# A change to a kernel

A Trainium2 kernel in Tile. Each change is traced through the code before it is run; then its result is given, and at the end why.

## The reference

~~~python
import numpy as np
import jax
import jax.numpy as jnp
def _softmax(x, axis=-1):
    return jax.nn.softmax(x, axis=axis)
def _gelu(x):
    return jax.nn.gelu(x, approximate=True)
def _silu(x):
    return jax.nn.silu(x)
def _sigmoid(x):
    return jax.nn.sigmoid(x)
def _layernorm(x, axis=-1, eps=1e-05):
    m = jnp.mean(x, axis=axis, keepdims=True)
    v = jnp.var(x, axis=axis, keepdims=True)
    return (x - m) / jnp.sqrt(v + eps)
def _scatter_add(tgt, idx, src, axis=0):
    return tgt.at[idx].add(src)
def _segment_sum(src, seg, n):
    return jax.ops.segment_sum(src, seg, n)
kernel_name = 'mk_xattn_ffn_d1_seqx_r8_feebc7'
def setup_inputs(seed: int=0):
    np.random.seed(seed)
    _w = jnp.asarray
    def _rec_inputs():
        import jax
        import jax.numpy as jnp
        _rk = jax.random.key(seed)
        x = 7.22e-05 + 1 * jax.random.normal(jax.random.fold_in(_rk, 1), (64, 128, 128), jnp.float32)
        _lenS = 128 - jax.random.randint(jax.random.fold_in(_rk, 7), (64,), 0, max(1, 128 // 4) + 1, jnp.int32)
        _lenS2 = 77 - jax.random.randint(jax.random.fold_in(_rk, 8), (64,), 0, max(1, 77 // 4) + 1, jnp.int32)
        _ctx_768P = jax.random.normal(jax.random.fold_in(_rk, 11), (64, 16, 96), jnp.float32)
        _ctx_768c = jax.random.dirichlet(jax.random.fold_in(_rk, 511), 0.3 * jnp.ones((16,), jnp.float32), (64, 77))
        _ctx_768t = jnp.einsum('bsk,bkd->bsd', _ctx_768c, _ctx_768P)
        _ctx_768t = _ctx_768t * jax.lax.rsqrt(jnp.mean(jnp.square(_ctx_768t)) + 1e-12) * 0.953939
        ctx_768 = -7.36909e-05 + 0.999899 * (_ctx_768t + 0.3 * jax.random.normal(jax.random.fold_in(_rk, 611), (64, 77, 96), jnp.float32))
        return (x, ctx_768)
    x, ctx_768 = _rec_inputs()
    def _L0_xattn_setup():
        import jax, jax.numpy as jnp
        import numpy as np
        NUM_HEADS = 16
        HEAD_DIM = 64
        INNER = NUM_HEADS * HEAD_DIM
        QUERY_DIM = 128
        CONTEXT_DIM = 96
        SCALE = HEAD_DIM ** (-0.5)
        key = jax.random.key(seed)
        ks = jax.random.split(key, 6)
        B, NQ, NKV = (8, 128, 256)
        query = jax.random.normal(ks[0], (B, NQ, QUERY_DIM), dtype=jnp.float32)
        context = jax.random.normal(ks[1], (B, NKV, CONTEXT_DIM), dtype=jnp.float32)
        w_q = jax.random.normal(ks[2], (QUERY_DIM, INNER), dtype=jnp.float32) * QUERY_DIM ** (-0.5)
        w_kv = jax.random.normal(ks[3], (CONTEXT_DIM, 2 * INNER), dtype=jnp.float32) * CONTEXT_DIM ** (-0.5)
        w_out = jax.random.normal(ks[4], (INNER, QUERY_DIM), dtype=jnp.float32) * INNER ** (-0.5)
        b_out = jax.random.normal(ks[5], (QUERY_DIM,), dtype=jnp.float32) * 0.01
        return {'query': query, 'context': context, 'w_q': w_q, 'w_kv': w_kv, 'w_out': w_out, 'b_out': b_out}
    _L0_xattn_all = _L0_xattn_setup()
    _L0_xattn_in = {k: v for k, v in _L0_xattn_all.items() if k in ('w_q', 'w_kv', 'w_out', 'b_out')}
    del _L0_xattn_all
    def _L0_ffn_setup():
        import jax, jax.numpy as jnp
        import numpy as np
        H = 128
        I = 176
        E = 8
        TOPK = 2
        ROUTING_SCALE = 1.0
        W_STD = 0.02
        key = jax.random.key(seed)
        ks = jax.random.split(key, 8)
        x = jax.random.normal(ks[0], (2, 128, H), dtype=jnp.float32)
        router_w = jax.random.normal(ks[1], (E, H), dtype=jnp.float32) * W_STD
        w1 = jax.random.normal(ks[2], (E, I, H), dtype=jnp.float32) * W_STD
        w2 = jax.random.normal(ks[3], (E, H, I), dtype=jnp.float32) * W_STD
        w3 = jax.random.normal(ks[4], (E, I, H), dtype=jnp.float32) * W_STD
        sw1 = jax.random.normal(ks[5], (I, H), dtype=jnp.float32) * W_STD
        sw2 = jax.random.normal(ks[6], (H, I), dtype=jnp.float32) * W_STD
        sw3 = jax.random.normal(ks[7], (I, H), dtype=jnp.float32) * W_STD
        return {'x': x, 'router_w': router_w, 'w1': w1, 'w2': w2, 'w3': w3, 'sw1': sw1, 'sw2': sw2, 'sw3': sw3}
    _L0_ffn_all = _L0_ffn_setup()
    _L0_ffn_in = {k: v for k, v in _L0_ffn_all.items() if k in ('router_w', 'w1', 'w2', 'w3', 'sw1', 'sw2', 'sw3')}
    del _L0_ffn_all
    return {'x': x, 'ctx_768': ctx_768, 'L0_xattn_w_q': _L0_xattn_in['w_q'], 'L0_xattn_w_kv': _L0_xattn_in['w_kv'], 'L0_xattn_w_out': _L0_xattn_in['w_out'], 'L0_xattn_b_out': _L0_xattn_in['b_out'], 'L0_ffn_router_w': _L0_ffn_in['router_w'], 'L0_ffn_w1': _L0_ffn_in['w1'], 'L0_ffn_w2': _L0_ffn_in['w2'], 'L0_ffn_w3': _L0_ffn_in['w3'], 'L0_ffn_sw1': _L0_ffn_in['sw1'], 'L0_ffn_sw2': _L0_ffn_in['sw2'], 'L0_ffn_sw3': _L0_ffn_in['sw3']}
def reference(x, ctx_768, L0_xattn_w_q, L0_xattn_w_kv, L0_xattn_w_out, L0_xattn_b_out, L0_ffn_router_w, L0_ffn_w1, L0_ffn_w2, L0_ffn_w3, L0_ffn_sw1, L0_ffn_sw2, L0_ffn_sw3):
    import jax
    import jax.numpy as jnp
    def _L0_xattn_ref(query, context, w_q, w_kv, w_out, b_out):
        import jax, jax.numpy as jnp
        import numpy as np
        NUM_HEADS = 16
        HEAD_DIM = 64
        INNER = NUM_HEADS * HEAD_DIM
        QUERY_DIM = 128
        CONTEXT_DIM = 96
        SCALE = HEAD_DIM ** (-0.5)
        B, NQ, _ = query.shape
        NKV = context.shape[1]
        q = query @ w_q
        kv = context @ w_kv
        k, v = jnp.split(kv, 2, axis=-1)
        q = q.reshape(B, NQ, NUM_HEADS, HEAD_DIM).transpose(0, 2, 1, 3)
        k = k.reshape(B, NKV, NUM_HEADS, HEAD_DIM).transpose(0, 2, 1, 3)
        v = v.reshape(B, NKV, NUM_HEADS, HEAD_DIM).transpose(0, 2, 1, 3)
        scores = jnp.einsum('bhqd,bhkd->bhqk', q, k) * SCALE
        attn = jax.nn.softmax(scores, axis=-1)
        out = jnp.einsum('bhqk,bhkd->bhqd', attn, v)
        out = out.transpose(0, 2, 1, 3).reshape(B, NQ, INNER)
        return out @ w_out + b_out
    def _L0_ffn_ref(x, router_w, w1, w2, w3, sw1, sw2, sw3):
        import jax, jax.numpy as jnp
        import numpy as np
        H = 128
        I = 176
        E = 8
        TOPK = 2
        ROUTING_SCALE = 1.0
        W_STD = 0.02
        B, S, _ = x.shape
        x2 = x.reshape(-1, H)
        T = x2.shape[0]
        logits = x2 @ router_w.T
        scores = jax.nn.softmax(logits, axis=-1)
        _, idx = jax.lax.top_k(scores, TOPK)
        rw = jax.lax.stop_gradient(jnp.take_along_axis(logits, idx, axis=-1))
        rw = rw * ROUTING_SCALE
        gate = jnp.zeros((T, E), dtype=x2.dtype)
        gate = gate.at[jnp.arange(T)[:, None], idx].add(rw)
        moe_out = jnp.zeros_like(x2)
        for e in range(E):
            h = jax.nn.silu(x2 @ w1[e].T) * (x2 @ w3[e].T)
            y = h @ w2[e].T
            moe_out = moe_out + gate[:, e:e + 1] * y
        sh = jax.nn.silu(x2 @ sw1.T) * (x2 @ sw3.T)
        moe_out = moe_out + sh @ sw2.T
        return moe_out.reshape(B, S, H)
    x = x + _L0_xattn_ref(_layernorm(x, axis=-1), ctx_768, L0_xattn_w_q, L0_xattn_w_kv, L0_xattn_w_out, L0_xattn_b_out)
    x = x + _L0_ffn_ref(_layernorm(x, axis=-1), L0_ffn_router_w, L0_ffn_w1, L0_ffn_w2, L0_ffn_w3, L0_ffn_sw1, L0_ffn_sw2, L0_ffn_sw3)
    return x
_drawn_inputs = setup_inputs
def setup_inputs(seed=0):
    import zlib
    import numpy as np
    out = dict(_drawn_inputs(seed))
    spreads = {}
    factors = {'L0_xattn_b_out': 5.546,
     'L0_ffn_router_w': 8.0,
     'L0_ffn_w1': 8.0,
     'L0_ffn_w2': 8.0,
     'L0_ffn_w3': 8.0,
     'L0_ffn_sw1': 8.0,
     'L0_ffn_sw2': 8.0,
     'L0_ffn_sw3': 8.0}
    for name, (base, spread) in spreads.items():
        noise = np.random.default_rng([zlib.crc32(name.encode()), seed]).standard_normal(out[name].shape)
        drawn = base * np.exp(spread * noise) if base else spread * noise
        out[name] = jnp.asarray(drawn.astype(out[name].dtype))
    for name, factor in factors.items():
        out[name] = (out[name] * factor).astype(out[name].dtype)
    return out
~~~

## The kernel

This version passes the check below. Lines that stand in the diff are not repeated here, as marked.

~~~python
# ... lines 1 to 10 stand in the diff
B, NQ, D = 64, 128, 128
NKV, DC = 77, 96
KP = 96
NH, HD = 16, 64
INNER = NH * HD
NT = NH * KP // 128
# ... lines 17 to 30 stand in the diff
def xattn_moe_kernel(
    ctx: ExitStack,
    tc: tile.TileContext,
    x: bass.AP,
    ctxT: bass.AP,
    wqT: bass.AP,
    wkT: bass.AP,
    wvT: bass.AP,
# ... lines 39 to 57 stand in the diff
    ident = const.tile([128, 128], F32, name="ident")
    make_identity(nc, ident)
    mhalf = const.tile([128, G], F32, name="mhalf")
    nc.gpsimd.memset(mhalf, -0.5)
# ... lines 62 to 81 stand in the diff
        cT = grp.tile([DC, G, KP], F32, tag="cT", name=f"cT_{g}", bufs=3)
        nc.sync.dma_start(out=cT, in_=ctxT[:, g * G : (g + 1) * G, :])
        return xg, cT
    ats = []
    for i in range(NAT):
# ... lines 87 to 129 stand in the diff
            for k in range(4):
                h = 4 * q + k
                nc.tensor.matmul(pw[:, k * D : (k + 1) * D], left[:, h, :], right[:, h, :], start=True, stop=True)
            to = dst[:, 4 * q : 4 * q + 4, :].rearrange("p h d -> p (h d)")
            if q % 2 == 0:
# ... lines 135 to 144 stand in the diff
        for h in range(NH):
            pk = bank(f"pk_{g}_{h}")
            nc.tensor.matmul(
                pk[:, :TK].rearrange("p (b k) -> p b k", k=NKV),
                wkq_sb[:, h, :],
                cT[:, :, :NKV],
                start=True,
                stop=True,
            )
            if h % 2 == 0:
                nc.scalar.copy(kx[:, h, :], pk[:, :TK])
# ... lines 156 to 167 stand in the diff
            ts, ks = slice(b * NQ, (b + 1) * NQ), slice(b * NKV, (b + 1) * NKV)
            ps = ps_s.tile([128, 2, 512], F32, tag="s", name=f"ps_{n}")
            for r in range(2):
                h = 8 * t + 4 * r
                nc.tensor.matmul(
                    ps[:, r, : 4 * NKV].rearrange("p (j k) -> p j k", k=NKV),
                    xnT[:, ts],
                    kx[:, h : h + 4, ks],
                    start=True,
                    stop=True,
                )
            sc = ps[:, :, : 4 * NKV].rearrange("p r (j k) -> p r j k", k=NKV)
            mx = small.tile([128, 2, 4], F32, tag="mx", name=f"mx_{n}")
            nc.vector.tensor_reduce(mx, sc, AX.X, ALU.max)
            full = ats[(2 * (g * G + b) + t) % NAT]
            at = full.rearrange("p (r j) k -> p r j k", r=2)[:, :, :, :NKV]
            nc.vector.tensor_tensor(at, sc, over_keys(mx), ALU.subtract)
            nc.scalar.activation(at, at, AF.Exp, scale=SCALE)
            sm = small.tile([128, 2, 4], F32, tag="sm", name=f"sm_{n}")
            nc.vector.tensor_reduce(sm, at, AX.X, ALU.add)
            ri = small.tile([128, 2, 4], F32, tag="ri", name=f"ri_{n}")
            nc.vector.reciprocal(ri, sm)
            nc.gpsimd.tensor_tensor(at, at, over_keys(ri), ALU.mult)
            return full
        def values(b):
            vo = bat.tile([128, NT, D], F32, tag="vo", name=f"vo_{g}_{b}", bufs=3)
            for i in range(3):
                pv = bank(f"pv_{g}_{b}_{i}")
                for r in range(4):
                    h, k = divmod(4 * i + r, 3)
                    nc.tensor.matmul(
                        pv[r * 32 : (r + 1) * 32],
                        cT[:, b, 32 * k : 32 * (k + 1)],
                        wvo_sb[:, h::4, :],
                        start=True,
                        stop=True,
                    )
                dst = vo[:, i::3, :]
                src = pv.rearrange("p (m d) -> p m d", d=D)
                if i == 1:
                    nc.vector.tensor_copy(dst, src)
                else:
                    nc.scalar.copy(dst, src)
            aT = bat.tile([128, NT, NQ], F32, tag="aT", name=f"aT_{g}_{b}", bufs=3)
            return vo, aT
        def transposed(b, t, at):
            n = f"{g}_{b}_{t}"
            aT = held[b][1]
            keys = at.rearrange("p h k -> p (h k)")
            for i, m in enumerate((4, 2)):
                pa = bank(f"pa_{n}_{i}")
                for j in range(m):
                    c = 512 * i + 128 * j
                    nc.tensor.transpose(pa[:, j * NQ : (j + 1) * NQ], keys[:, c : c + 128], ident)
                dst = aT[:, 6 * t + 4 * i : 6 * t + 4 * i + m, :].rearrange("p m q -> p (m q)")
                if i == 0:
                    nc.scalar.copy(dst, pa)
                else:
                    nc.vector.tensor_copy(dst, pa[:, : m * NQ])
        def project_out(b):
            vo, aT = held[b]
# ... lines 229 to 235 stand in the diff
            if i < len(units):
                b, t = units[i]
                at[i] = scores(b, t)
                if t == 0:
                    held[b] = values(b)
            k = i - AHEAD
            if 0 <= k < len(units):
                transposed(*units[k], at.pop(k))
# ... lines 244 to 254 stand in the diff
            return small.tile([128, G], F32, tag=tag, name=f"{tag}_{g}", bufs=2)
        pl = bank(f"pl_{g}")
        for b in range(G):
            nc.tensor.matmul(
                pl[:, b * E : (b + 1) * E], x2T[:, b * NQ : (b + 1) * NQ], rw_sb, start=True, stop=True
            )
        lg = t3("lg")
        nc.vector.tensor_copy(lg.rearrange("p b e -> p (b e)"), pl[:, : G * E])
# ... lines 263 to 371 stand in the diff
        "wqT": a["L0_xattn_w_q"].T,
        "wkT": a["L0_xattn_w_kv"][:, :INNER].T,
        "wvT": a["L0_xattn_w_kv"][:, INNER:].T,
# ... lines 375 to 385 stand in the diff
    import concourse.bacc as _bacc
    import concourse.tile as _tile
    from concourse.bass_utils import run_bass_kernel_spmd as _run
    nc = _bacc.Bacc("TRN2", target_bir_lowering=False, num_devices=1)
    arrays, args = {}, []
    for name, v in _laid_out(inputs).items():
        v = _np.ascontiguousarray(v)
        arrays[f"in_{name}_dram"] = v
        args.append(nc.dram_tensor(f"in_{name}_dram", v.shape, mybir.dt.from_np(v.dtype), kind="ExternalInput").ap())
    out = nc.dram_tensor("out_0_dram", (B, NQ, D), F32, kind="ExternalOutput").ap()
    with _tile.TileContext(nc) as tc:
        xattn_moe_kernel(tc, *args, out)
    r = _run(nc, [arrays], core_ids=[0])
    return r.results[0]["out_0_dram"]
~~~

## The check

Each version is built for the chip and then run in the instruction-level simulator with its race detector on. The run must end, and the outputs must be finite and agree with the reference within bounds. A version can fail by a data race, a semaphore race, a deadlock, NaN or inf, wrong values, a read of memory that it has not written, or a refusal by the build. The simulator fills memory that was never written with NaN and refuses most reads of bytes that still belong to an earlier tile. Tile gives a tile its slot at its first write; tiles of one tag take their slots in the order in which the code first writes them, while other ready work may be reordered; a deadlock over slots is found when the kernel is built.

## Change 1, to the kernel above

~~~diff
--- before.py
+++ after.py
@@ -1,10 +1,12 @@
-from contextlib import ExitStack
+from contextlib import ExitStack, nullcontext
 import concourse.bass as bass
 import concourse.tile as tile
 from concourse import mybir
 from concourse._compat import with_exitstack
 from concourse.masks import make_identity
 F32 = mybir.dt.float32
+BF16 = mybir.dt.bfloat16
+I32 = mybir.dt.int32
 AF = mybir.ActivationFunctionType
 ALU = mybir.AluOpType
 AX = mybir.AxisListType
@@ -17,14 +19,20 @@
 E, I = 8, 176
 IR = I - 128
 HI = 64 + IR
-NPAIR = E // 2
+W1, W3, WR, W2F, W2R, WALL = 0, 128, 256, 256 + HI, 384 + HI, 512 + HI
 G = 4
 NG = B // G
+SETS = (4, 4, 4, 4)
+QUAD = 4
+def n_quads(n):
+    return -(-(2 * n * G * NQ // 128 + E - 1) // QUAD)
 T = G * NQ
 TK = G * NKV
 EPS = 1e-5
 AHEAD = 2
 NAT = 4
+NHR = 2
+NX1 = 11
 LEAST = 2.0**-126
 SCALE = HD ** -0.5
 @with_exitstack
@@ -39,19 +47,15 @@
     w_out: bass.AP,
     b_out: bass.AP,
     rwT: bass.AP,
-    w13: bass.AP,
-    w2f: bass.AP,
-    w2r: bass.AP,
-    sw13: bass.AP,
-    sw2: bass.AP,
+    wx: bass.AP,
+    wsh: bass.AP,
     out: bass.AP,
 ):
     nc = tc.nc
     PSUM = bass.MemoryType.PSUM
     const = ctx.enter_context(tc.tile_pool(name="const", bufs=1))
     grp = ctx.enter_context(tc.tile_pool(name="grp", bufs=2))
-    bat = ctx.enter_context(tc.tile_pool(name="bat", bufs=2))
-    ffn = ctx.enter_context(tc.tile_pool(name="ffn", bufs=2))
+    dram = ctx.enter_context(tc.tile_pool(name="dram", bufs=1, space=bass.MemoryType.DRAM))
     small = ctx.enter_context(tc.tile_pool(name="small", bufs=3))
     ps_s = ctx.enter_context(tc.tile_pool(name="ps_s", bufs=2, space=PSUM))
     ps_g = ctx.enter_context(tc.tile_pool(name="ps_g", bufs=4, space=PSUM))
@@ -62,20 +66,28 @@
     rank = const.tile([128, G, E], F32, name="rank")
     for e in range(E):
         nc.gpsimd.memset(rank[:, :, e : e + 1], float(E - e))
-    wqT_sb = const.tile([HD, NH, D], F32, name="wqT_sb")
-    wkT_sb = const.tile([HD, NH, DC], F32, name="wkT_sb")
+    most = max(SETS)
+    rows = most * T
+    nb = QUAD * n_quads(most)
+    upto = const.tile([128, E, E], F32, name="upto")
+    nc.gpsimd.memset(upto, 0.0)
+    first_row = const.tile([128, E], F32, name="first_row")
+    for e in range(E):
+        nc.gpsimd.memset(upto[:, e, : e + 1], 1.0)
+        nc.gpsimd.memset(first_row[:, e : e + 1], float(e * rows))
+    block_no = const.tile([128, nb], F32, name="block_no")
+    nc.gpsimd.iota(block_no, [[1, nb]], base=0, channel_multiplier=0, allow_small_or_imprecise_dtypes=True)
+    block_row = const.tile([128, nb], F32, name="block_row")
+    nc.gpsimd.iota(block_row, [[128, nb]], base=0, channel_multiplier=0, allow_small_or_imprecise_dtypes=True)
+    ones = const.tile([128, 128], BF16, name="ones")
+    nc.gpsimd.memset(ones, 1.0)
+    before = const.tile([128, 128], BF16, name="before")
+    nc.gpsimd.affine_select(before, ones, [[1, 128]], ALU.is_gt, 0.0, base=0, channel_multiplier=-1)
     wkq_sb = const.tile([DC, NH, D], F32, name="wkq_sb")
-    wvT_sb = const.tile([HD, NH, DC], F32, name="wvT_sb")
     wvo_sb = const.tile([DC, NH, D], F32, name="wvo_sb")
-    wo_sb = const.tile([HD, NH, D], F32, name="wo_sb")
     bo_sb = const.tile([128, D], F32, name="bo_sb")
     rw_sb = const.tile([D, E], F32, name="rw_sb")
-    w13_sb = const.tile([D, NPAIR, 6, 128], F32, name="w13_sb")
-    w2f_sb = const.tile([128, E, D], F32, name="w2f_sb")
-    w2r_sb = const.tile([HI, NPAIR, 2 * D], F32, name="w2r_sb")
-    sw13_sb = const.tile([D, 2 * I], F32, name="sw13_sb")
-    sw2f_sb = const.tile([128, D], F32, name="sw2f_sb")
-    sw2r_sb = const.tile([IR, D], F32, name="sw2r_sb")
+    wsh_sb = const.tile([128, WALL], F32, name="wsh_sb")
     def load_inputs(g):
         xg = grp.tile([128, G, D], F32, tag="xg", name=f"xg_{g}", bufs=3)
         nc.sync.dma_start(out=xg, in_=x[g * G : (g + 1) * G].rearrange("b t d -> t b d"))
@@ -87,43 +99,8 @@
         a = const.tile([128, 8, KP], F32, name=f"at_{i}")
         nc.gpsimd.memset(a, 0.0)
         ats.append(a)
-    first = load_inputs(0)
-    nc.scalar.dma_start(out=wqT_sb, in_=wqT.rearrange("(h p) d -> p h d", p=HD))
-    nc.gpsimd.dma_start(out=wkT_sb, in_=wkT.rearrange("(h p) d -> p h d", p=HD))
-    nc.gpsimd.dma_start(out=wvT_sb, in_=wvT.rearrange("(h p) d -> p h d", p=HD))
-    nc.scalar.dma_start(out=wo_sb, in_=w_out.rearrange("(h p) d -> p h d", p=HD))
-    nc.scalar.dma_start(out=bo_sb, in_=b_out.rearrange("(o d) -> o d", o=1).broadcast_to([128, D]))
-    nc.gpsimd.dma_start(out=rw_sb, in_=rwT)
-    nc.gpsimd.dma_start(out=w13_sb, in_=w13)
-    nc.gpsimd.dma_start(out=w2f_sb, in_=w2f)
-    nc.gpsimd.dma_start(out=w2r_sb, in_=w2r)
-    nc.gpsimd.dma_start(out=sw13_sb, in_=sw13)
-    nc.gpsimd.dma_start(out=sw2f_sb, in_=sw2[:128])
-    nc.gpsimd.dma_start(out=sw2r_sb, in_=sw2[128:])
     def bank(name, p=128):
         return ps_g.tile([128, 512], F32, tag="g", name=name)[:p]
-    def layernorm_T(src, tag, name):
-        st = small.tile([128, G, 6], F32, tag="st", name=f"st_{name}")
-        mv = small.tile([128, G, 2], F32, tag="mv", name=f"mv_{name}")
-        for b in range(G):
-            nc.vector.bn_stats(st[:, b, :], src[:, b, :])
-        for b in range(G):
-            nc.vector.bn_aggr(mv[:, b, :], st[:, b, :])
-        ve = small.tile([128, G], F32, tag="ve", name=f"ve_{name}")
-        nc.vector.tensor_scalar(ve, mv[:, :, 1], EPS, None, ALU.add)
-        rs = small.tile([128, G], F32, tag="rs", name=f"rs_{name}")
-        nc.gpsimd.tensor_tensor(rs, ve, mhalf, ALU.pow)
-        xn = grp.tile([128, G, D], F32, tag="xn", name=f"xn_{name}")
-        for b in range(G):
-            nc.vector.tensor_scalar(
-                xn[:, b, :], src[:, b, :], mv[:, b, 0:1], rs[:, b : b + 1], ALU.subtract, ALU.mult
-            )
-        pt = bank(f"pxT_{name}")
-        for b in range(G):
-            nc.tensor.transpose(pt[:, b * 128 : (b + 1) * 128], xn[:, b, :], ident)
-        xT = grp.tile([D, T], F32, tag=tag, name=f"{tag}_{name}")
-        nc.scalar.copy(xT, pt)
-        return xT
     def fold_weights(dst, left, right, name):
         for q in range(NH // 4):
             pw = bank(f"{name}_{q}", DC)
@@ -135,10 +112,57 @@
                 nc.scalar.copy(to, pw)
             else:
                 nc.vector.tensor_copy(to, pw)
+    first = load_inputs(0)
+    with tc.tile_pool(name="fold", bufs=1) as fold:
+        wqT_sb = fold.tile([HD, NH, D], F32, name="wqT_sb")
+        wkT_sb = fold.tile([HD, NH, DC], F32, name="wkT_sb")
+        wvT_sb = fold.tile([HD, NH, DC], F32, name="wvT_sb")
+        wo_sb = fold.tile([HD, NH, D], F32, name="wo_sb")
+        nc.scalar.dma_start(out=wqT_sb, in_=wqT.rearrange("(h p) d -> p h d", p=HD))
+        nc.gpsimd.dma_start(out=wkT_sb, in_=wkT.rearrange("(h p) d -> p h d", p=HD))
+        nc.gpsimd.dma_start(out=wvT_sb, in_=wvT.rearrange("(h p) d -> p h d", p=HD))
+        nc.scalar.dma_start(out=wo_sb, in_=w_out.rearrange("(h p) d -> p h d", p=HD))
+        fold_weights(wkq_sb, wkT_sb, wqT_sb, "pwq")
+        fold_weights(wvo_sb, wvT_sb, wo_sb, "pwv")
+    bat = ctx.enter_context(tc.tile_pool(name="bat", bufs=2))
+    ffn = ctx.enter_context(tc.tile_pool(name="ffn", bufs=2))
+    per_set = ctx.enter_context(tc.tile_pool(name="per_set", bufs=3))
+    nc.scalar.dma_start(out=bo_sb, in_=b_out.rearrange("(o d) -> o d", o=1).broadcast_to([128, D]))
+    nc.gpsimd.dma_start(out=rw_sb, in_=rwT)
+    nc.gpsimd.dma_start(out=wsh_sb, in_=wsh)
+    hrs = []
+    for i in range(NHR):
+        h = const.tile([128, T], F32, name=f"hr_{i}")
+        nc.gpsimd.memset(h, 0.0)
+        hrs.append(h)
+    sent = [dram.tile([E * rows + nb * 128, D], F32, name=f"sent_{i}") for i in range(len(SETS))]
+    answers = [dram.tile([QUAD * n_quads(n) * 128, D], F32, name=f"answers_{i}") for i, n in enumerate(SETS)]
+    def layernorm_T(src, tag, name):
+        st = small.tile([128, G, 6], F32, tag="st", name=f"st_{name}")
+        mv = small.tile([128, G, 2], F32, tag="mv", name=f"mv_{name}")
+        for b in range(G):
+            nc.vector.bn_stats(st[:, b, :], src[:, b, :])
+        for b in range(G):
+            nc.vector.bn_aggr(mv[:, b, :], st[:, b, :])
+        ve = small.tile([128, G], F32, tag="ve", name=f"ve_{name}")
+        nc.vector.tensor_scalar(ve, mv[:, :, 1], EPS, None, ALU.add)
+        rs = small.tile([128, G], F32, tag="rs", name=f"rs_{name}")
+        nc.gpsimd.tensor_tensor(rs, ve, mhalf, ALU.pow)
+        xn = grp.tile([128, G, D], F32, tag="xn", name=f"xn_{name}")
+        for b in range(G):
+            nc.vector.tensor_scalar(
+                xn[:, b, :], src[:, b, :], mv[:, b, 0:1], rs[:, b : b + 1], ALU.subtract, ALU.mult
+            )
+        pt = bank(f"pxT_{name}")
+        for b in range(G):
+            nc.tensor.transpose(pt[:, b * 128 : (b + 1) * 128], xn[:, b, :], ident)
+        xT = grp.tile([D, T], F32, tag=tag, name=f"{tag}_{name}")
+        nc.scalar.copy(xT, pt)
+        return xn, xT
     def project(g, xg, cT):
-        xb = grp.tile([128, G, D], F32, tag="xb", name=f"xb_{g}")
+        x1 = grp.tile([128, G, D], F32, tag="x1", name=f"x1_{g}", bufs=NX1)
         nc.gpsimd.tensor_tensor(
-            xb, xg, bo_sb.rearrange("p (o d) -> p o d", o=1).broadcast_to([128, G, D]), ALU.add
+            x1, xg, bo_sb.rearrange("p (o d) -> p o d", o=1).broadcast_to([128, G, D]), ALU.add
         )
         kx = grp.tile([D, NH, TK], F32, tag="kx", name=f"kx_{g}")
         xnT = None
@@ -156,12 +180,11 @@
             else:
                 nc.vector.tensor_copy(kx[:, h, :], pk[:, :TK])
             if h == 7:
-                xnT = layernorm_T(xg, "xnT", f"a{g}")
-        return xb, xnT, kx
+                xnT = layernorm_T(xg, "xnT", f"a{g}")[1]
+        return x1, xnT, kx
     def over_keys(a):
         return a.rearrange("p r (j o) -> p r j o", o=1).broadcast_to([128, 2, 4, NKV])
-    def attention(g, cT, xb, xnT, kx):
-        x1 = grp.tile([128, G, D], F32, tag="x1", name=f"x1_{g}")
+    def attention(g, cT, x1, xnT, kx):
         held = {}
         def scores(b, t):
             n = f"{g}_{b}_{t}"
@@ -229,7 +252,7 @@
             py = bank(f"py_{g}_{b}")
             for m in range(NT):
                 nc.tensor.matmul(py[:, :D], aT[:, m, :], vo[:, m, :], start=(m == 0), stop=(m == NT - 1))
-            nc.vector.tensor_tensor(x1[:, b, :], py[:, :D], xb[:, b, :], ALU.add)
+            nc.vector.tensor_tensor(x1[:, b, :], py[:, :D], x1[:, b, :], ALU.add)
         units = [(b, t) for b in range(G) for t in range(2)]
         at = {}
         for i in range(len(units) + AHEAD + 1):
@@ -244,11 +267,10 @@
             k -= 1
             if 0 <= k < len(units) and units[k][1] == 1:
                 project_out(units[k][0])
-        return x1
-    def gates(g, x2T):
+    def wide(a, shape):
+        return a.rearrange("p (b o) -> p b o", o=1).broadcast_to(shape)
+    def choose(g, x2T):
         shape = [128, G, E]
-        def wide(a):
-            return a.rearrange("p (b o) -> p b o", o=1).broadcast_to(shape)
         def t3(tag):
             return small.tile(shape, F32, tag=tag, name=f"{tag}_{g}", bufs=2)
         def t2(tag):
@@ -263,109 +285,276 @@
         m = t2("gm")
         nc.vector.tensor_reduce(m, lg, AX.X, ALU.max)
         sc = t3("gsc")
-        nc.vector.tensor_tensor(sc, lg, wide(m), ALU.subtract)
+        nc.vector.tensor_tensor(sc, lg, wide(m, shape), ALU.subtract)
         nc.scalar.activation(sc, sc, AF.Exp)
         s = t2("gs")
         nc.vector.tensor_reduce(s, sc, AX.X, ALU.add)
         ri = t2("gri")
         nc.vector.reciprocal(ri, s)
-        nc.vector.tensor_tensor(sc, sc, wide(ri), ALU.mult)
+        nc.vector.tensor_tensor(sc, sc, wide(ri, shape), ALU.mult)
         nc.vector.scalar_tensor_tensor(sc, sc, LEAST, sc, ALU.is_ge, ALU.mult)
+        oh = small.tile([128, 2, G, E], F32, tag="oh", name=f"oh_{g}", bufs=2)
         def first_max(src, k):
             mk = t2(f"gm{k}")
             nc.vector.tensor_reduce(mk, src, AX.X, ALU.max)
             eq = t3(f"geq{k}")
-            nc.vector.tensor_tensor(eq, src, wide(mk), ALU.is_equal)
+            nc.vector.tensor_tensor(eq, src, wide(mk, shape), ALU.is_equal)
             nc.vector.tensor_tensor(eq, eq, rank, ALU.mult)
             ik = t2(f"gi{k}")
             nc.vector.tensor_reduce(ik, eq, AX.X, ALU.max)
-            nc.vector.tensor_tensor(eq, eq, wide(ik), ALU.is_equal)
-            return eq
-        one = first_max(sc, 1)
+            nc.vector.tensor_tensor(oh[:, k], eq, wide(ik, shape), ALU.is_equal)
+        first_max(sc, 0)
         rest = t3("grest")
-        nc.vector.scalar_tensor_tensor(rest, one, -2.0, sc, ALU.mult, ALU.add)
-        two = first_max(rest, 2)
-        gate = t3("gate")
-        nc.vector.tensor_tensor(gate, one, two, ALU.add)
-        nc.vector.tensor_tensor(gate, gate, lg, ALU.mult)
-        return gate
-    def feed_forward(g, x1, x2T, gate):
-        def hidden(p):
-            shared = p == NPAIR
-            hs = []
-            for i in range(2 if shared else 3):
-                if shared:
-                    m = 128 if i == 0 else IR
-                    l1 = sw13_sb[:, i * 128 : i * 128 + m]
-                    l3 = sw13_sb[:, I + i * 128 : I + i * 128 + m]
-                else:
-                    m = 128 if i < 2 else HI
-                    l1 = w13_sb[:, p, 2 * i, :m]
-                    l3 = w13_sb[:, p, 2 * i + 1, :m]
-                n = f"{g}_{p}_{i}"
-                p1 = bank(f"p1_{n}", m)
-                nc.tensor.matmul(p1, l1, x2T, start=True, stop=True)
-                p3 = bank(f"p3_{n}", m)
-                nc.tensor.matmul(p3, l3, x2T, start=True, stop=True)
-                a = ffn.tile([128, T], F32, tag="a", name=f"a_{n}", bufs=3)[:m]
-                nc.scalar.activation(a, p1, AF.Silu)
-                h = ffn.tile([128, T], F32, tag=f"h{i}", name=f"h_{n}")[:m]
-                nc.vector.tensor_tensor(h, a, p3, ALU.mult)
-                hs.append(h)
-            return hs
-        def combined(p, hs):
-            shared = p == NPAIR
+        nc.vector.scalar_tensor_tensor(rest, oh[:, 0], -2.0, sc, ALU.mult, ALU.add)
+        first_max(rest, 1)
+        return oh, lg
+    class Set:
+        def __init__(self, i, start):
+            self.i, self.start, self.n = i, start, SETS[i]
+            self.quads = n_quads(self.n)
+            k = most * 2 * G
+            self.pos = per_set.tile([128, k], F32, tag="pos", name=f"pos_{i}")
+            self.gate = per_set.tile([128, k], F32, tag="gate", name=f"gate_{i}")
+            self.ohs = per_set.tile([128, k, E], F32, tag="ohs", name=f"ohs_{i}")
+            self.back = per_set.tile([128, k], I32, tag="back", name=f"back_{i}")
+            self.count = None
+            self.x1 = []
+            self.scatters = []
+    def dispatch(st, g, xn, oh, lg):
+        j = len(st.x1)
+        c = slice(j * 2 * G, (j + 1) * 2 * G)
+        nc.gpsimd.tensor_copy(st.ohs[:, c, :].rearrange("p k e -> p (k e)"), oh.rearrange("p c b e -> p (c b e)"))
+        sel = small.tile([128, G, E], BF16, tag="sel", name=f"sel_{g}", bufs=2)
+        nc.vector.tensor_tensor(sel, oh[:, 0], oh[:, 1], ALU.add)
+        pr = bank(f"pr_{g}")[:, : G * E]
+        nc.tensor.matmul(pr, before, sel.rearrange("p b e -> p (b e)"), start=True, stop=False)
+        if j:
+            earlier = st.count.rearrange("p (o e) -> p o e", o=1).broadcast_to([128, G, E])
+            nc.tensor.matmul(pr.rearrange("p (b e) -> p b e", e=E), ones, earlier, start=False, stop=False)
+        for k in range(1, G):
+            nc.tensor.matmul(
+                pr[:, k * E :],
+                ones,
+                sel[:, : G - k, :].rearrange("p b e -> p (b e)"),
+                start=False,
+                stop=(k == G - 1),
+            )
+        at = small.tile([128, G, E], F32, tag="place", name=f"place_{g}", bufs=2)
+        nc.vector.tensor_tensor(
+            at,
+            pr.rearrange("p (b e) -> p b e", e=E),
+            first_row.rearrange("p (o e) -> p o e", o=1).broadcast_to([128, G, E]),
+            ALU.add,
+        )
+        for src, to in ((at, st.pos), (lg, st.gate)):
+            m = small.tile([128, 2, G, E], F32, tag="picked", name=f"picked_{g}", bufs=2)
+            for k in range(2):
+                nc.vector.tensor_tensor(m[:, k], oh[:, k], src, ALU.mult)
+            nc.vector.tensor_reduce(to[:, c], m.rearrange("p c b e -> p (c b) e"), AX.X, ALU.add)
+        row = small.tile([128, 2 * G], I32, tag="row", name=f"row_{g}", bufs=2)
+        nc.vector.tensor_copy(row, st.pos[:, c])
+        for k in range(2):
             for b in range(G):
-                ts = slice(b * NQ, (b + 1) * NQ)
-                py = bank(f"pf_{g}_{p}_{b}")
-                if shared:
-                    nc.tensor.matmul(py[:, :D], hs[0][:, ts], sw2f_sb, start=True, stop=False)
-                    nc.tensor.matmul(py[:, :D], hs[1][:, ts], sw2r_sb, start=False, stop=True)
-                    nc.vector.tensor_tensor(x1[:, b, :], py[:, :D], x1[:, b, :], ALU.add)
-                    continue
-                nc.tensor.matmul(py[:, : 2 * D], hs[2][:, ts], w2r_sb[:, p, :], start=True, stop=False)
-                for k in range(2):
-                    nc.tensor.matmul(
-                        py[:, k * D : (k + 1) * D], hs[k][:, ts], w2f_sb[:, 2 * p + k, :], start=False, stop=(k == 1)
-                    )
-                for k in range(2):
-                    e = 2 * p + k
-                    nc.vector.scalar_tensor_tensor(
-                        x1[:, b, :], py[:, k * D : (k + 1) * D], gate[:, b, e : e + 1], x1[:, b, :], ALU.mult, ALU.add
-                    )
-        hs = hidden(0)
-        for p in range(NPAIR + 1):
-            ahead = hidden(p + 1) if p < NPAIR else None
-            combined(p, hs)
-            hs = ahead
+                i = k * G + b
+                ins = nc.gpsimd.indirect_dma_start(
+                    out=sent[st.i],
+                    out_offset=bass.IndirectOffsetOnAxis(ap=row[:, i : i + 1], axis=0),
+                    in_=xn[:, b, :],
+                    in_offset=None,
+                )
+                for other in st.scatters:
+                    tc.declare_no_dep(ins.ins, other.ins, reason="rows of their own")
+                st.scatters.append(ins)
+        count = small.tile([128, E], BF16, tag="count", name=f"count_{g}", bufs=2)
+        part = small.tile([128, E], F32, tag="part", name=f"part_{g}", bufs=2)
+        nc.vector.tensor_reduce(part, sel.rearrange("p b e -> p e b"), AX.X, ALU.add)
+        if j:
+            nc.vector.tensor_tensor(count, part, st.count, ALU.add)
+        else:
+            nc.vector.tensor_copy(count, part)
+        st.count = count
+    def tables(st):
+        n = st.i
+        nq = QUAD * st.quads
+        pc = bank(f"pc_{n}")[:, :E]
+        nc.tensor.matmul(pc, ones, st.count, start=True, stop=True)
+        cnt = small.tile([128, E], F32, tag="cnt", name=f"cnt_{n}", bufs=1)
+        nc.vector.tensor_copy(cnt, pc)
+        nj = st.n * G
+        c1 = small.tile([128, E, nj], F32, tag="c1", name=f"c1_{n}", bufs=1)
+        nc.vector.tensor_tensor(
+            c1,
+            wide(cnt, [128, E, nj]),
+            block_row[:, :nj].rearrange("p (o j) -> p o j", o=1).broadcast_to([128, E, nj]),
+            ALU.is_gt,
+        )
+        blocks = small.tile([128, E], F32, tag="blocks", name=f"blocks_{n}", bufs=1)
+        nc.vector.tensor_reduce(blocks, c1, AX.X, ALU.add)
+        c2 = small.tile([128, E, E], F32, tag="c2", name=f"c2_{n}", bufs=1)
+        nc.vector.tensor_tensor(
+            c2, upto, blocks.rearrange("p (o e) -> p o e", o=1).broadcast_to([128, E, E]), ALU.mult
+        )
+        last = small.tile([128, E], F32, tag="last", name=f"last_{n}", bufs=1)
+        nc.vector.tensor_reduce(last, c2, AX.X, ALU.add)
+        c3 = small.tile([128, nq, E], F32, tag="c3", name=f"c3_{n}", bufs=1)
+        nc.vector.tensor_tensor(
+            c3,
+            wide(block_no[:, :nq], [128, nq, E]),
+            last.rearrange("p (o e) -> p o e", o=1).broadcast_to([128, nq, E]),
+            ALU.is_ge,
+        )
+        ex = small.tile([128, nq], F32, tag="ex", name=f"ex_{n}", bufs=1)
+        nc.vector.tensor_reduce(ex, c3, AX.X, ALU.add)
+        nc.vector.tensor_tensor(
+            c3, c3, blocks.rearrange("p (o e) -> p o e", o=1).broadcast_to([128, nq, E]), ALU.mult
+        )
+        done = small.tile([128, nq], F32, tag="done", name=f"done_{n}", bufs=1)
+        nc.vector.tensor_reduce(done, c3, AX.X, ALU.add)
+        r = small.tile([128, nq], F32, tag="r", name=f"r_{n}", bufs=1)
+        nc.vector.scalar_tensor_tensor(r, done, -128.0, block_row[:, :nq], ALU.mult, ALU.add)
+        st.from_row = per_set.tile([128, nq], I32, tag="from_row", name=f"from_row_{n}")
+        nc.vector.scalar_tensor_tensor(st.from_row, ex, float(rows), r, ALU.mult, ALU.add)
+        st.w_row = per_set.tile([128, nq], I32, tag="w_row", name=f"w_row_{n}")
+        nc.vector.tensor_scalar(st.w_row, ex, float(E - 1), 128.0, ALU.min, ALU.mult)
+        d = small.tile([128, E], F32, tag="d", name=f"d_{n}", bufs=1)
+        nc.vector.tensor_tensor(d, last, blocks, ALU.subtract)
+        nc.vector.scalar_tensor_tensor(d, d, -128.0, first_row, ALU.mult, ALU.add)
+        k = st.n * 2 * G
+        nc.vector.tensor_tensor(
+            st.ohs[:, :k, :],
+            st.ohs[:, :k, :],
+            d.rearrange("p (o e) -> p o e", o=1).broadcast_to([128, k, E]),
+            ALU.mult,
+        )
+        off = small.tile([128, k], F32, tag="off", name=f"off_{n}", bufs=1)
+        nc.vector.tensor_reduce(off, st.ohs[:, :k, :], AX.X, ALU.add)
+        nc.vector.tensor_tensor(st.back[:, :k], st.pos[:, :k], off, ALU.subtract)
+    hr_no = [0]
+    last_load = []
+    def hidden(name, up):
+        p1 = bank(f"p1_{name}")
+        up(p1, W1, 128)
+        p3 = bank(f"p3_{name}")
+        up(p3, W3, 128)
+        a = ffn.tile([128, T], F32, tag="a", name=f"a_{name}")
+        nc.scalar.activation(a, p1, AF.Silu)
+        h = ffn.tile([128, T], F32, tag="h", name=f"h_{name}")
+        nc.vector.tensor_tensor(h, a, p3, ALU.mult)
+        pr = bank(f"ph_{name}")
+        up(pr, WR, HI)
+        ar = ffn.tile([128, T], F32, tag="ar", name=f"ar_{name}")
+        nc.scalar.activation(ar[64:HI], pr[:IR], AF.Silu)
+        hr = hrs[hr_no[0] % NHR]
+        hr_no[0] += 1
+        nc.vector.tensor_tensor(hr[:IR], ar[64:HI], pr[64:HI], ALU.mult)
+        return h, hr
+    def shared_expert(g, x1, x2T):
+        def up(to, c, m):
+            nc.tensor.matmul(to[:m], wsh_sb[:, c : c + m], x2T, start=True, stop=True)
+        h, hr = hidden(f"s{g}", up)
+        py = bank(f"pf_{g}")
+        for b in range(G):
+            ts = slice(b * NQ, (b + 1) * NQ)
+            nc.tensor.matmul(py[:, ts], h[:, ts], wsh_sb[:, W2F:W2R], start=True, stop=False)
+            nc.tensor.matmul(py[:, ts], hr[:, ts], wsh_sb[:, W2R:], start=False, stop=True)
+        x1f = x1.rearrange("p b d -> p (b d)")
+        nc.vector.tensor_tensor(x1f, py, x1f, ALU.add)
+    def experts(st, q):
+        name = f"{st.i}_{q}"
+        ws = []
+        pt = bank(f"pt_{name}")
+        for j in range(QUAD):
+            k = QUAD * q + j
+            xb = ffn.tile([128, D], F32, tag="xb", name=f"xb_{name}_{j}", bufs=6)
+            w = ffn.tile([128, WALL], F32, tag="w", name=f"w_{name}_{j}", bufs=5)
+            with tc.issue_after(last_load[0].ins) if last_load else nullcontext():
+                fr = nc.sync.value_load(st.from_row[0:1, k : k + 1], min_val=0, max_val=E * rows + (nb - 1) * 128)
+                nc.sync.dma_start(out=xb, in_=sent[st.i][bass.ds(fr, 128), :])
+                wr = nc.sync.value_load(st.w_row[0:1, k : k + 1], min_val=0, max_val=(E - 1) * 128)
+                last_load[:] = [nc.sync.dma_start(out=w, in_=wx[bass.ds(wr, 128), :])]
+            ws.append(w)
+            nc.tensor.transpose(pt[:, j * 128 : (j + 1) * 128], xb, ident)
+        xT = ffn.tile([D, T], F32, tag="xT", name=f"xT_{name}")
+        nc.scalar.copy(xT, pt)
+        def up(to, c, m):
+            for j in range(QUAD):
+                ts = slice(j * 128, (j + 1) * 128)
+                nc.tensor.matmul(to[:m, ts], ws[j][:, c : c + m], xT[:, ts], start=True, stop=True)
+        h, hr = hidden(name, up)
+        py = bank(f"pq_{name}")
+        for j in range(QUAD):
+            ts = slice(j * 128, (j + 1) * 128)
+            nc.tensor.matmul(py[:, ts], h[:, ts], ws[j][:, W2F:W2R], start=True, stop=False)
+            nc.tensor.matmul(py[:, ts], hr[:, ts], ws[j][:, W2R:], start=False, stop=True)
+        y = ffn.tile([128, QUAD, D], F32, tag="y", name=f"y_{name}")
+        nc.scalar.copy(y.rearrange("p j d -> p (j d)"), py)
+        r = slice(q * QUAD * 128, (q + 1) * QUAD * 128)
+        nc.sync.dma_start(out=answers[st.i][r, :].rearrange("(j p) d -> p j d", p=128), in_=y)
+    def combine(st, j):
+        g, x1 = st.start + j, st.x1[j]
+        for b in range(G):
+            for k in range(2):
+                i = (2 * j + k) * G + b
+                ya = ffn.tile([128, D], F32, tag="ya", name=f"ya_{g}_{b}_{k}", bufs=6)
+                nc.gpsimd.indirect_dma_start(
+                    out=ya,
+                    out_offset=None,
+                    in_=answers[st.i],
+                    in_offset=bass.IndirectOffsetOnAxis(ap=st.back[:, i : i + 1], axis=0),
+                )
+                nc.vector.scalar_tensor_tensor(
+                    x1[:, b, :], ya, st.gate[:, i : i + 1], x1[:, b, :], ALU.mult, ALU.add
+                )
         nc.sync.dma_start(out=out[g * G : (g + 1) * G].rearrange("b t d -> t b d"), in_=x1)
-    fold_weights(wkq_sb, wkT_sb, wqT_sb, "pwq")
-    fold_weights(wvo_sb, wvT_sb, wo_sb, "pwv")
     cT = first[1]
     projected = project(0, *first)
-    for g in range(NG):
-        loaded = load_inputs(g + 1) if g + 1 < NG else None
-        x1 = attention(g, cT, *projected)
-        if loaded is not None:
-            cT = loaded[1]
-            projected = project(g + 1, *loaded)
-        x2T = layernorm_T(x1, "x2T", f"f{g}")
-        gate = gates(g, x2T)
-        feed_forward(g, x1, x2T, gate)
+    g = 0
+    before_it = two_before = None
+    for i, n in enumerate(SETS):
+        st = Set(i, g)
+        for j in range(n):
+            loaded = load_inputs(g + 1) if g + 1 < NG else None
+            x1 = projected[0]
+            attention(g, cT, *projected)
+            if loaded is not None:
+                cT = loaded[1]
+                projected = project(g + 1, *loaded)
+            xn, x2T = layernorm_T(x1, "x2T", f"f{g}")
+            oh, lg = choose(g, x2T)
+            dispatch(st, g, xn, oh, lg)
+            st.x1.append(x1)
+            if j == n - 1:
+                tables(st)
+            shared_expert(g, x1, x2T)
+            if before_it is not None:
+                p = before_it
+                for q in range(p.quads * j // n, p.quads * (j + 1) // n):
+                    experts(p, q)
+            if two_before is not None:
+                p = two_before
+                for k in range(p.n * j // n, p.n * (j + 1) // n):
+                    combine(p, k)
+            g += 1
+        two_before, before_it = before_it, st
+    for q in range(before_it.quads):
+        experts(before_it, q)
+    for p in (two_before, before_it):
+        for k in range(p.n):
+            combine(p, k)
 def _laid_out(inputs):
     import numpy as np
     a = {k: np.asarray(v) for k, v in inputs.items()}
     f = np.float32
-    w1, w3 = (a[f"L0_ffn_{n}"].transpose(2, 0, 1) for n in ("w1", "w3"))
-    w13 = np.zeros((D, NPAIR, 6, 128), f)
-    for k, w in enumerate((w1, w3)):
-        for r in range(2):
-            w13[:, :, 2 * r + k, :] = w[:, r::2, :128]
-            w13[:, :, 4 + k, 64 * r : 64 * r + IR] = w[:, r::2, 128:]
-    w2 = a["L0_ffn_w2"].transpose(2, 0, 1)
-    w2r = np.zeros((HI, NPAIR, 2 * D), f)
-    for r in range(2):
-        w2r[64 * r : 64 * r + IR, :, r * D : (r + 1) * D] = w2[128:, r::2, :]
+    def packed(w1, w3, w2):
+        w = np.zeros((128, WALL), f)
+        w[:, W1:W3] = w1[:128].T
+        w[:, W3:WR] = w3[:128].T
+        w[:, WR : WR + IR] = w1[128:].T
+        w[:, WR + 64 : W2F] = w3[128:].T
+        w[:, W2F:W2R] = w2[:, :128].T
+        w[:IR, W2R:] = w2[:, 128:].T
+        return w
+    w1, w2, w3 = (a[f"L0_ffn_w{n}"] for n in (1, 2, 3))
     return {
         "x": a["x"],
         "ctxT": np.pad(a["ctx_768"].transpose(2, 0, 1), ((0, 0), (0, 0), (0, KP - NKV))),
@@ -375,11 +564,8 @@
         "w_out": a["L0_xattn_w_out"],
         "b_out": a["L0_xattn_b_out"],
         "rwT": a["L0_ffn_router_w"].T,
-        "w13": w13,
-        "w2f": w2[:128],
-        "w2r": w2r,
-        "sw13": np.concatenate([a["L0_ffn_sw1"].T, a["L0_ffn_sw3"].T], axis=1),
-        "sw2": a["L0_ffn_sw2"].T,
+        "wx": np.concatenate([packed(w1[e], w3[e], w2[e]) for e in range(E)]),
+        "wsh": packed(a["L0_ffn_sw1"], a["L0_ffn_sw3"], a["L0_ffn_sw2"]),
     }
 def kernel(**inputs):
     import numpy as _np
~~~

### Trace

1. Hunks in order.
 - Constants: `SETS`, `QUAD`, `n_quads`, `NX1 = 11`, `NHR = 2`, and packed columns `W1..WALL` with `WALL` = 512+112 = 624.
 - Arguments: `wx`, `wsh` replace five weights. Pools `dram`, `per_set` and a scoped `fold` are new.
 - Const tiles `upto`, `first_row`, `block_no`, `block_row`, `ones`, `before`, `wsh_sb`, `hrs`.
 - DRAM tiles `sent` and `answers`, one per set.
 - `project`/`attention`: `xb` becomes `x1`, updated in place.
 - `choose`, `dispatch`, `tables`, `hidden`, `shared_expert`, `experts`, `combine` replace the dense gate and FFN.
 - New main loop; `_laid_out` packs the weights.

2. Sizes. `n_quads(4)`: 2·4·512/128 = 32, plus 7 gives 39, rounded up to 10 quads. `rows` = 2048, `nb` = 40. `sent` has 8·2048 + 40·128 = 21504 rows of 128 floats; `answers` has 5120 rows. Each set scatters 4·512·2 = 4096 rows.

3. Does SBUF still fit? Bytes per partition:
 - const: ident 512, mhalf 32, rank 128, upto 256, first_row 32, block tables 320, ones and before 512, folded weights 16384, bias 512, router 32, wsh 2496, ats 12288, hrs 4096: 37600.
 - grp: xg 6144, cT 4608, xn, xnT, x2T 12288, x1 22528, kx 39424: 84992.
 - small, each tile rounded to 32: about 6976.
 - bat: 36864.
 - ffn: a, h, ar 12288, xb 3072, w 12480, xT 4096, y 4096, ya 3072: 39104.
 - per_set: 1728·3 = 5184.
 The sum is 210720. The Trainium skill's SBUF page gives about 208 KiB usable, so about 2,100 bytes remain. `fold` (28 KiB) closes before `bat` opens.

4. Does `x1` run out of slots? In set 2, j=0, `project(9)` comes before `combine` of group 0, so x1_0..x1_9 live: 10. At j=1, group 0 is done and x1_1..x1_10 live. The last trips have the same shape, and 11 slots cover it. `per_set` has 3 slots; set 3 reuses set 0's, and set 0's combines finished during set 2.

5. Is the rank arithmetic right? `before[p,f]` keeps ones where f-p > 0, so the matmul counts tokens with smaller partition. `pr[:, k*E:]` adds `sel[:, :G-k]`, so batch b gains every earlier batch of the group. `earlier` adds the preceding groups of the set. Only the first matmul has `start=True`, and it covers all 32 columns, so later ones accumulate. The 0/1 values and small counts are exact in bf16, and `tensor_reduce` writes F32 `part`, not bf16. Closed by `nc.vector.tensor_reduce(part, ...)`.

6. Do the block tables agree with the scatter? `from_row = ex*2048 + 128*(k - done)`. `back = pos - off`, with `off = e*2048 - 128*(last-blocks)`, hence place + 128·first block of e. The index `(2*j + k)*G + b` matches the column order of `c = slice(j*2*G, ...)` with `(c b)` inside. `w_row` is min(ex,7)·128, within 1024 rows. Row numbers stay below 2^24, exact in fp32.

7. Partition ranges in `hidden`: `up(pr, WR, HI)` writes partitions 0..111; w1's remainder lands in 0..47, w3's in 64..111. `ar[64:HI]` and `hr[:IR]` have 48 partitions each. `hr` rows 48..127 come from `nc.gpsimd.memset(h, 0.0)` and are never overwritten. The packed rows beyond 48 are zero. Closed.

8. Are the scatters and later reads ordered? `declare_no_dep` joins only scatters of one set, whose destination rows differ by construction (unique rank per expert). Reads of `sent[st.i]` likely remain ordered after those scatters. `answers` is written by `experts` and read by `combine` later in program order; the dependency stands likewise.

9. Can the sync queue jam? `issue_after(last_load...)` only keeps loads in program order. The load for the next quad's second block waits for a `w` slot freed by this quad's `py` matmuls, which need only loads issued earlier. `y` has two slots, freed by stores of earlier quads. No cycle appears in the printed order.

10. Who writes the rows that `experts` reads? `in_=sent[st.i][bass.ds(fr, 128), :]` always reads 128 whole rows. The only writer of `sent` is the `indirect_dma_start` in `dispatch`; no line fills the DRAM tile first. Take an expert with 500 tokens: 4 blocks, 512 rows read, 12 rows never written.

11. Could the counts happen to fill every block? Even then total blocks cannot exceed 39, since 4096 rows over eight experts give at most 32 + 7. Loop `experts` over q = 0..9 runs k = 0..39. For k = 39, `c3` counts all eight experts, ex = 8, and `from_row` = 16384 + 128·(39-total). That is the tail region, whereas every scatter row is at most 7·2048 + 2047 = 16383. So block 39 reads 128 never-written rows on every schedule, in every set.

12. Where do those bytes go? If the read itself is not refused, they reach `xb` as NaN, then `nc.tensor.transpose(pt...)`, then matmuls, `Silu`, `y` and `answers`. The Trainium skill's TensorE page describes the transpose as `in.T @ identity` in a transpose mode; if it only moves data, NaN stays in its token column through `h[:, ts]`, and `back` never names that answer row. Then the final output could be finite. That does not undo the read itself, which the stated check counts as a failure.

13. Weighing. Space, slots, ranks and ordering close. The design relies on padding rows being harmless garbage, yet no line writes them. The fault is certain in each set, first in set 0's experts, run during set 1. The forecast is a read of DRAM never written, its NaN showing right after. The chance of passing rests on such confined garbage being tolerated.

Verdict before the run: it reads memory that it has not written, or goes out of bounds (chance of passing: 30 in 100).

### Result

The version produced NaN or inf.

~~~text
NonfiniteError: sent_0_208 has 4736 nan elements, 28.90625%
~~~

## Trying a fix

Step 10 found it. In `sent_0_208`, 4736 NaN elements at 28.90625% mean 16384 read, one 128 by 128 block, with 37 rows no scatter wrote. This repair fills `sent` before `dispatch`; step 11's tail needs it too, so every row is zeroed.

~~~diff
--- before.py
+++ after.py
@@ -138,4 +138,10 @@
     sent = [dram.tile([E * rows + nb * 128, D], F32, name=f"sent_{i}") for i in range(len(SETS))]
     answers = [dram.tile([QUAD * n_quads(n) * 128, D], F32, name=f"answers_{i}") for i, n in enumerate(SETS)]
+    zero_rows = hrs[0][:, :D].rearrange("p (o d) -> p o d", o=1)
+    for s in sent:
+        nc.sync.dma_start(
+            out=s.rearrange("(p j) d -> p j d", p=128),
+            in_=zero_rows.broadcast_to([128, (E * rows + nb * 128) // 128, D]),
+        )
     def layernorm_T(src, tag, name):
         st = small.tile([128, G, 6], F32, tag="st", name=f"st_{name}")
~~~

Each fill writes 128 times 168 rows, all 21504 of a set, from `hrs[0]` while it still holds zeros, so no SBUF is added. Tile should hold the scatters behind the fill and the first write of `hr[:IR]` behind the source reads. The risks are the `declare_no_dep` pairs hiding the fill from later scatters, a refusal of the repeated SBUF source, and a second fault behind the NaN. Together they leave moderate odds. Chance of passing: 72 in 100.

The patched version passed the check.

The passing run confirms that unwritten rows of `sent` were the fault; the patched version was not run on a chip. It cures it: all 21504 rows of each set, partial blocks and tail alike, are zeroed before the scatters. It adds order: the first scatter of a set waits for its fill, and the first write of `hrs[0]` after its memset waits for all four. It also zeroes rows that the scatters write again.

## Why change 1 failed

The deciding rule is the check's own: memory that was never written holds NaN, and a DMA's F32 read of it fails even where no result of those rows is used. Before the change the feed-forward took each group's tokens straight from `x2T` in SBUF, written whole by `nc.scalar.copy(xT, pt)`, and no DRAM scratch stood between.

On a chip the rows would hold leftovers. `back` never names their answers, but whether the transpose confines a NaN to its own token is left open here, so harm is unclear; not run.

The trace in hindsight. Step 10 decided it, and it holds: 128-row reads, one scattering writer, no fill. The verdict named a read of unwritten memory, and step 13 expected NaN right after; the message reports NaN elements, not a refused read, so the cause is right and the reported kind differs.

The reported block is a partial one, step 10's case. Step 11's block 39 also stands in the failing version, and the patched version zeroes the tail that it reads. Step 12's doubt, whether finite outputs could save the run, is settled for the check: it stops at the NaN read.

To carry over. When dense work becomes routed blocks of fixed size, compare the rows each block reads with the rows the scatter writes, for partial last blocks and for blocks past the last expert, even if no result of those rows is used.
